# A change to a kernel

A Trainium2 kernel in raw Bass. Each change is traced through the code before it is run; then its result is given, and at the end why.

## The inputs

From the reference program:

~~~python
kernel_name = 'mk_lm_tower_d1_tok_ids1024_r4_5ae3b3'
~~~

The reference program's inputs, by name, type and shape:

~~~text
x: int32 [2, 2048]
L0_tok_U: float32 [25000, 64]
L0_tok_s: float32 [64]
L0_tok_Vt: float32 [64, 256]
L0_attn_keys: float32 [1, 1024, 256]
L0_attn_values: float32 [1, 1024, 256]
L0_attn_Wq_w: float32 [256, 256]
L0_attn_Wq_b: float32 [256]
L0_attn_Wk_w: float32 [256, 256]
L0_attn_Wk_b: float32 [256]
L0_attn_Wv_w: float32 [256, 256]
L0_attn_Wv_b: float32 [256]
L0_ffn_wg: float32 [256, 8]
L0_ffn_W: float32 [8, 256, 256]
L0_ffn_b: float32 [8, 256]
~~~

## The kernel

This version passes the check below. Parts that the changes do not touch are left out, as marked.

~~~python
# ... lines 1 to 5 stand in the diff
ACT = mybir.ActivationFunctionType
AX = mybir.AxisListType
F32 = mybir.dt.float32
BF16 = mybir.dt.bfloat16
I32 = mybir.dt.int32
P = 128
V, R = 25000, 64
H = 256
KC = H // P
B, S, T = 2, 2048, 1024
NH = 16
DH = H // NH
HG = 4
NG = NH // HG
SB = 512
NSB = S // SB
NBLK = B * NG * NSB
TT = T // P
J = 8
TG = P * J
NTG = B * S // TG
E = 8
CAP = B * S // E
EPS = 1e-5
SCALE = float(DH) ** -0.5
PIECES = (0, 0, 0, 1, 1, 2)
KPIECES = (0, 1, 2, 0, 1, 0)
KR = 16 * len(PIECES)
AHEAD = 13
# ... lines 35 to 40 stand in the diff
    def mark(self, ins):
        ins.then_inc(self.sem, 1)
        self.n += 1
        return self.n
    def link(self, ins):
        self.mark(ins)
        self.eng.wait_ge(self.sem, self.n)
def build(nc, x, U, s_rank, Vt, keys, values, Wq_w, Wq_b, Wk_w, Wk_b, Wv_w, Wv_b, wg, We, be, out):
    with ExitStack() as ctx:
        def sb(name, shape, dt=F32):
            return ctx.enter_context(nc.sbuf_tensor(name, shape, dt))
        def sem(name):
            return ctx.enter_context(nc.semaphore(name))
        q_dram = nc.dram_tensor("q_dram", (3, NBLK, HG * DH, SB), BF16).ap()
        k_dram = nc.dram_tensor("k_dram", (3, H, T), BF16).ap()
        a_dram = nc.dram_tensor("a_dram", (NBLK, P, SB), F32).ap()
        xd_dram = nc.dram_tensor("xd_dram", (E * CAP, PAY), F32).ap()
        rd_dram = nc.dram_tensor("rd_dram", (NBLK, HG, SB), F32).ap()
        res = sb("res", [P, NTG, J * H])
        kst = sb("kst", [P, NH * T], BF16)
        qst = sb("qst", [P, 4, HG, SB], BF16)
        vaug = sb("vaug", [P, NG, TT * HG * 32])
        vblk = sb("vblk", [P, TT, HG, 32])
        probs_area = sb("probs_area", [P, 2 * J * PAY])
        probs = probs_area[:, 0:4 * RING * SB].rearrange("p (r s) -> p r s", s=2 * SB)
        acc = sb("acc", [P, 2, SB])
# ... lines 67 to 73 left out
        mrow = sb("mrow", [P, 32], BF16)
        idx = sb("idx", [P, NTG * J], I32)
        srank = sb("srank", [R, 1])
        vt = sb("vt", [R, H])
        bq = sb("bq", [P, KC])
        bk = sb("bk", [P, KC])
        bv = sb("bv", [1, H])
        wgs = sb("wgs", [P, KC, E])
        early = sb("early", [P, 7680])
# ... lines 83 to 89 stand in the diff
        ri = sb("ri", [P, J], I32)
        rt = sb("rt", [P, J])
        rstd = sb("rstd", [P, 2, J])
        eidi = sb("eidi", [P, E], I32)
        eid = sb("eid", [P, E])
        rank8 = sb("rank8", [P, E])
        tidi = sb("tidi", [P, J], I32)
        tid = sb("tid", [P, J])
        lg = sb("lg", [P, J, E])
# ... lines 99 to 110 left out
        sidx = sb("sidx", [P, NTG, J], I32)
        pay_area = sb("pay_area", [P, 2 * J * PAY])
        oidx = sb("oidx", [P, 4, HG], I32)
        empty = sb("empty", [P, 4, HG])
        nmr = sb("nmr", [P, 2, J])
        def view(k):
            return probs[:, 2 * k:2 * k + 2, :].rearrange("p a b -> p (a b)")
        y_v = view(0).rearrange("p (j h) -> p j h", j=J)
        yT_v = view(1).rearrange("p (k t) -> p k t", k=KC)
        q32_v = view(2).rearrange("p (k t) -> p k t", k=KC)
        r_v = view(3).rearrange("p (k t) -> p k t", k=KC)
        kst32 = kst[:, :].bitcast(F32)
        flat = probs[:, :, :].rearrange("p a b -> p (a b)")
        pay = [a[:, n * J * PAY:(n + 1) * J * PAY].rearrange("p (j h) -> p j h", j=J)
               for a in (pay_area, probs_area) for n in range(2)]
        x_load = [p[:, 0:HG] for p in pay]
# ... lines 127 to 132 stand in the diff
        rdb = [early[:, 4608:6656], vaug[:, 0:2].rearrange("p a b -> p (a b)")]
        y2T = [a.rearrange("p (k t) -> p k t", k=KC) for a in
               [rdb[0]] + 3 * [vaug[:, 2:4].rearrange("p a b -> p (a b)")]]
        xe_T = [vaug[:, 2 + n].rearrange("p (c t) -> p c t", c=KC) for n in range(2)]
        we_load = kst32[:, 0:4096].rearrange("p (e c h) -> p e c h", e=E, c=KC)
        we_T = kst32[:, 4096:8192].rearrange("p (e n) -> p e n", e=E)
        flat = res[:, :, :].rearrange("p g n -> p (g n)")
        y_out = flat[:, 0:4096].rearrange("p (e n h) -> p e n h", e=4, n=HG)
        y_sum = flat[:, 4096:6144].rearrange("p (e n h) -> p e n h", e=2, n=HG)
        bb = flat[:, 6144:7168].rearrange("p (e h) -> p e h", e=4)
        we_now = flat[:, 7168:8192].rearrange("p (e n) -> p e n", e=2)
        ps = ctx.enter_context(nc.psum_tensor("ps", [P, 8, 512], F32))
        MAX_BANK, PV_BANK = 3, 7
        EXP_BANK = (0, 1, 2, 1)
        EXP_BACK = (4, 2, 4, 2)
# ... lines 148 to 154 stand in the diff
            lg_shifted ex_ready cnt_ready pre_ready sidx_ready scattered x_loaded0 x_loaded1 x_loaded2 x_loaded3
            xT_ready xT_kept e_ready0 e_ready1 y_free0 y_free1 e_chain y_chain y_out_ready we_kept
            out_stored0 out_stored1 out_stored2 out_stored3 base_stored den_loaded we_loaded rden_ready rden_stored
            h2_ready num_scaled weT_ready weT_kept rstd_ready zset p_chain ohs sp_go pool_go pe_go dve_go""".split()
        sm = {n: sem(n) for n in names}
        def stand(eng, name):
            eng.sem_inc(sm[name], 1)
        block = ctx.enter_context(nc.Block())
        @block.sync
        def _(sp):
            sp.dma_start(idx[:, :].rearrange("p (b h j) -> p b h j", b=B, j=J),
                         x.rearrange("b (h p j) -> p b h j", p=P, j=J)).then_inc(sm["idx_loaded"], 16)
            for n, w in ((1, Wk_w), (0, Wq_w), (2, Wv_w)):
                sp.dma_start(wload[:, n], w.rearrange("(c p) h -> p c h", p=P)).then_inc(sm["w_loaded"], 16)
                if n == 1:
                    sp.dma_start(keys_in, keys.rearrange("o (n p) h -> p (o n) h", p=P)).then_inc(sm["keys_loaded"], 16)
            sp.dma_start(bq[:, :], Wq_b.rearrange("(c p) -> p c", p=P), allow_slow_non_contiguous=True).then_inc(sm["c_loaded"], 16)
            sp.dma_start(bk[:, :], Wk_b.rearrange("(c p) -> p c", p=P), allow_slow_non_contiguous=True).then_inc(sm["c_loaded"], 16)
            sp.dma_start(bv[:, :], Wv_b.rearrange("(o h) -> o h", o=1)).then_inc(sm["c_loaded"], 16)
            sp.dma_start(srank[:, :], s_rank.rearrange("(r o) -> r o", o=1), allow_slow_non_contiguous=True).then_inc(sm["c_loaded"], 16)
            sp.dma_start(vt[:, :], Vt).then_inc(sm["c_loaded"], 16)
            sp.dma_start(wgs[:, :, :], wg.rearrange("(c p) e -> p c e", p=P)).then_inc(sm["c_loaded"], 16)
# ... lines 177 to 183 stand in the diff
                             k_dram[pc].rearrange("(h i) t -> i h t", i=DH)).then_inc(sm["k_stacked"], 16)
            def store_q(g):
                sp.wait_ge(sm["q_split"], g + 2)
                for r in range(3):
                    for c in range(KC):
# ... lines 189 to 196 stand in the diff
                                 q_dram[pc, ds(i, 1)].rearrange("o (j i) s -> (o i) j s", i=DH)
                                 ).then_inc(sm["q_loaded"], 16)
            def load_v(i, half):
                n = HALF_V
                sp.dma_start(vblk[:, 4 * half:4 * half + 4].rearrange("p t j c -> p (t j c)"),
                             vaug[:, ds((i // NSB) % NG, 1), half * n:(half + 1) * n].rearrange("p o n -> p (o n)")
                             ).then_inc(sm["vb_loaded" if half else "va_loaded"], 16)
            def load_m(i):
                sp.wait_ge(sm["mrow_ready"], i + 1)
                for c in range(2):
                    row = qst[KR + c:KR + c + 1, ds(i % 4, 1)].rearrange("p o j (t q s) -> p (o j t) q s", q=4, s=32)
                    for q in range(4):
                        sp.dma_start(row[:, :, q, :], mrow[32 * q + 16 * c:32 * q + 16 * c + 16, :]
                                     ).then_inc(sm["m_loaded"], 16)
# ... lines 211 to 227 stand in the diff
                sp.dma_start(a_dram[ds(i, 1)].rearrange("o p s -> (o p) s"),
                             acc[:, ds(i % 2, 1)].rearrange("p o s -> p (o s)")).then_inc(sm["acc_stored"], 16)
            def block_sp(i, first=False, more_q=True, more=True, mid=None, end=None):
                sp.wait_ge(sm["pv_done"], TT * i)
                load_v(i, 1)
                if not first:
                    store_acc(i - 1)
                if more_q:
                    sp.wait_ge(sm["scores_ready"], HG * TT * i)
                    sp.wait_ge(sm["q_loaded"], 96 * (i + 3))
                    load_q(i + 3)
                if more:
                    load_m(i + 1)
                    if mid:
                        mid()
                    sp.wait_ge(sm["pv_done"], TT * i + 4)
                    load_v(i + 1, 0)
                if end:
                    end()
            block_sp(0, first=True)
# ... lines 248 to 257 stand in the diff
                sp.wait_ge(sm["rden_ready"], b + 1)
                sp.dma_start(rd_dram[n * b:n * (b + 1)].rearrange("n j s -> (n j) s"), rden[64 * b:64 * b + 64]
                             ).then_inc(sm["rden_stored"], 16)
            def load_att(g):
                for q in range(2):
                    for j in range(HG):
                        p0 = 64 * q + DH * j
                        n0 = 8 * g + 4 * q
                        sp.dma_start(num[g % 2][p0:p0 + DH].rearrange("p (n s) -> p n s", n=4),
                                     a_dram[n0:n0 + 4, 32 * j:32 * j + DH].rearrange("n x s -> x n s")
# ... lines 268 to 270 left out
                for q in range(2):
                    for j in range(HG):
                        p0 = 64 * q + DH * j
                        n0 = 8 * g + 4 * q
                        sp.dma_start(rdb[g % 2][p0:p0 + DH].rearrange("p (n s) -> p n s", n=4),
                                     rd_dram[n0:n0 + 4, j].unsqueeze(0).broadcast_to([DH, 4, SB])
                                     ).then_inc(sm[f"att_loaded{g}"], 16)
            def store_base(g):
                sp.wait_ge(sm["h2_ready"], g + 1)
                sp.dma_start(out[g * TG:(g + 1) * TG].rearrange("(p j) h -> p j h", p=P), pay[g][:, :, H:2 * H]
                             ).then_inc(sm["base_stored"], 16)
            def att0():
                store_rden(0)
                load_att(0)
            def att1():
# ... lines 286 to 300 stand in the diff
            sp.wait_ge(sm["lg_ready"], 1)
            load_att(2)
            sp.dma_start(we_load, We.rearrange("e (c p) h -> p e c h", p=P)).then_inc(sm["we_loaded"], 16)
            load_att(3)
            store_base(2)
            store_base(3)
            sp.wait_ge(sm["scattered"], NTG * J * 16)
            def load_expert(e, par):
                sp.dma_start(x_load[par], xd_dram[ds(e * CAP, CAP)].rearrange("(n p) h -> p n h", p=P)
                             ).then_inc(sm[f"x_loaded{par}"], 16)
                sp.dma_start(bb[:, par], be[ds(e, 1)].broadcast_to([P, H])).then_inc(sm[f"x_loaded{par}"], 16)
            sp.wait_ge(sm["base_stored"], NTG * 16)
# ... lines 313 to 318 left out
        def _(pool):
# ... lines 320 to 325 left out
                                       base=0, pattern=[[1, P]], channel_multiplier=-1))
            ch.link(pool.iota(eidi[:, :], [[1, E]], 0, 0))
            ch.link(pool.iota(tidi[:, :], [[1, J]], 1, J))
            ch.link(pool.tensor_copy(identb[:, :], ident[:, :]))
            ch.link(pool.tensor_copy(eid[:, :], eidi[:, :]))
            ch.link(pool.tensor_copy(tid[:, :], tidi[:, :]))
            pool.tensor_scalar(rank8[:, :], eid[:, :], -1.0, float(E), ALU.mult, ALU.add).then_inc(sm["const_made"], 1)
            pool.wait_ge(sm["idx_loaded"], 16)
            for g in range(NTG):
# ... lines 335 to 340 stand in the diff
                pool.dma_start(xd_dram[n * CAP:(n + 1) * CAP, :].rearrange("(p j) h -> p (j h)", p=P), zeros
                               ).then_inc(sm["zeroed"], 16)
            pool.wait_ge(sm["zeroed"], 16 * E)
            for g in range(2):
                pool.wait_ge(sm[f"att_loaded{g}"], 16 * 16)
                pool.tensor_tensor(num[g], num[g], rdb[g], ALU.mult).then_inc(sm["num_scaled"], 1)
                pool.wait_ge(sm["num_scaled"], g + 1)
                pool.tensor_tensor(pay[g][:, :, H:2 * H], res[:, g].rearrange("p (j h) -> p j h", j=J),
                                   num[g].rearrange("p (j h) -> p j h", j=J), ALU.add).then_inc(sm["h2_ready"], 1)
            pool.wait_ge(sm["zeroed"], 16 * E)
            for g in range(NTG):
# ... lines 352 to 356 left out
            pool.wait_ge(sm["base_stored"], 16 * NTG)
            with pool.Fori(0, E // 4) as u:
                for par in range(4):
                    pool.wait_ge(sm["y_out_ready"], 4 * u + par + 1)
                    stand(pool, "pool_go")
                    for n in range(4):
                        pool.indirect_dma_start(
                            out, bass.IndirectOffsetOnAxis(ap=oidx[:, par, n:n + 1], axis=0), y_out[:, par, n], None,
                            bounds_check=B * S - 1, oob_is_err=False).then_inc(sm[f"out_stored{par}"], 16)
# ... lines 366 to 368 left out
        def _(pe):
            pe.wait_ge(sm["w_loaded"], 48)
            pe.wait_ge(sm["const_made"], 1)
            for n, w in enumerate((1, 0, 2)):
                for k in range(KC):
                    for c in range(KC):
                        mm = pe.transpose(ps[:, n, (k * KC + c) * P:(k * KC + c + 1) * P],
                                          wload[:, w, c, k * P:(k + 1) * P], ident[:, :])
                mm.then_inc(sm["wT_ready"], 1)
            def turn_rows(st, src):
                for m in range(4):
                    k, q = m // 2, m % 2
                    if m >= 2:
                        pe.wait_ge(sm["turned_kept"], 4 * st + m - 1)
                    elif st:
                        pe.wait_ge(sm["projected_kept"], 4 * (st - 1) + m + 3)
                    for n in range(4):
                        mm = pe.transpose(ps[:, 6 + m % 2, n * P:(n + 1) * P], src[:, 4 * q + n, k * P:(k + 1) * P], ident[:, :])
                    mm.then_inc(sm["turned"], 1)
            def project(st, w):
                pe.wait_ge(sm["turned_kept"], 4 * st + 4)
                for m in range(4):
                    if m >= 2:
                        pe.wait_ge(sm["projected_kept"], 4 * st + m - 1)
                    if w == 2:
                        for u in range(2):
                            n, o = 2 * m + u, ps[:, 6 + m % 2, u * H:(u + 1) * H]
                            for k in range(KC):
                                pe.matmul(o, yT_v[:, k, n * P:(n + 1) * P], wT[:, 2, k, :], start=(k == 0), stop=False)
                            mm = pe.matmul(o, ones[0:1, :], bv[:, :], start=False, stop=True)
                    else:
                        c, n = m // 2, m % 2
                        for k in range(KC):
                            mm = pe.matmul(ps[:, 6 + m % 2, :], wT[:, w, k, c * P:(c + 1) * P],
                                           yT_v[:, k, n * 512:(n + 1) * 512], start=(k == 0), stop=(k == 1))
                    mm.then_inc(sm["projected"], 1)
            def embed(g):
# ... lines 406 to 408 left out
                for q in range(2):
                    for n in range(4):
                        mm = pe.transpose(ps[0:R, q, n * P:(n + 1) * P], gemb[:, g, 4 * q + n, :], ident[:, :])
# ... lines 412 to 415 left out
                for j in range(J):
                    mm = pe.matmul(ps[:, 2 + j // 2, (j % 2) * H:(j % 2 + 1) * H], uT[:, j * P:(j + 1) * P], vt[:, :],
# ... lines 418 to 427 left out
            pe.wait_ge(sm["c_loaded"], 6 * 16)
            embed(0)
            pe.wait_ge(sm["values_loaded"], 16)
            turn_rows(1, values_in)
            pe.wait_ge(sm["ones_made"], 1)
            project(1, 2)
            for g in range(1, NTG):
                embed(g)
# ... lines 436 to 442 stand in the diff
            def maximum(m, t, gi, u):
                if t == 0 and u == 0:
                    pe.wait_ge(sm["q_loaded"], 96 * (m + 1))
                hg = (m // NSB) % NG
                j, half, st = 2 * (t % 2) + u // 2, u % 2, t // 2
                if not (isinstance(gi, int) and gi == 0):
                    pe.wait_ge(sm["max_done"], 4 * gi + u - 3)
                pe.matmul(ps[:, MAX_BANK + u, :],
                          qst[0:KR, ds(m % 4, 1), j, st * P:(st + 1) * P].rearrange("p o s -> p (o s)"),
                          kst[0:KR, ds((hg * HG + j) * T + half * 512, 512)],
                          start=True, stop=True).then_inc(sm["max_ready"], 1)
            def score(i, t, j):
                hg = (i // NSB) % NG
                n = HG * TT * i + HG * t + j + 1 - EXP_BACK[j]
                if not (isinstance(n, int) and n < 1):
                    pe.wait_ge(sm["exp_done"], n)
                pe.matmul(ps[:, EXP_BANK[j], :], kst[0:KR + 2, ds((hg * HG + j) * T + t * P, P)],
                          qst[0:KR + 2, ds(i % 4, 1), j, :].rearrange("p o s -> p (o s)"),
                          start=True, stop=True).then_inc(sm["scores_ready"], 1)
            def pv(i, t):
                pe.wait_ge(sm["exp_done"], HG * (TT * i + t + 1))
                if t == 0:
                    pe.wait_ge(sm["va_loaded"], 16 * (i + 1))
                    pe.wait_ge(sm["acc_ready"], i)
                if t == 4:
                    pe.wait_ge(sm["vb_loaded"], 16 * (i + 1))
                for j in range(HG):
                    mm = pe.matmul(ps[32 * j:32 * j + 32, PV_BANK, :], vblk[:, t, j, :],
# ... lines 471 to 473 left out
            def block_pe(i, first=False, ahead=TT, extra={}):
                pe.wait_ge(sm["m_loaded"], 128 * (i + 1))
                for t in range(TT):
# ... lines 477 to 479 left out
                    for step in "s0 m0 s1 s2 m1 pv s3 m2 m3".split():
# ... lines 481 to 493 left out
            with pe.Fori(0, (NBLK - 4) // 2) as u:
                for par in range(2):
                    block_pe(2 * u + par + 1)
            block_pe(NBLK - 3)
            block_pe(NBLK - 2, ahead=2 * TT - AHEAD)
            TURN_BANK = ((3, 4, 5, 6), (0, 1, 2, 4), (3, 5, 6, 7), (0, 1, 2, 4))
            def turn_y2(g):
                pe.wait_ge(sm["y2_ready"], g + 1)
                for k in range(KC):
                    for q in range(2):
                        for n in range(4):
                            mm = pe.transpose(ps[:, TURN_BANK[g][2 * k + q], n * P:(n + 1) * P],
                                              pay[g][:, 4 * q + n, k * P:(k + 1) * P], ident[:, :])
                        mm.then_inc(sm["tT_ready"], 1)
            def logits(g):
                pe.wait_ge(sm["tT_kept"], 4 * g + 4)
                for j in range(J):
                    for k in range(KC):
                        mm = pe.matmul(ps[:, TURN_BANK[g][0], j * E:(j + 1) * E], y2T[g][:, k, j * P:(j + 1) * P], wgs[:, k, :],
                                       start=(k == 0), stop=(k == 1))
                mm.then_inc(sm["lg_ready"], 1)
            def prefix(g):
                pe.wait_ge(sm["cnt_ready"], g + 1)
                bank = TURN_BANK[g][0]
                pe.matmul(ps[:, bank, 64:64 + E], upper[:, :], cnt[:, :], start=True, stop=True)
                pe.matmul(ps[:, bank, 80:80 + E], ones[:, :], cnt[:, :], start=True, stop=True).then_inc(sm["pre_ready"], 1)
            def turn_we(experts):
                for e in experts:
                    if e >= 3:
                        pe.wait_ge(sm["weT_kept"], e - 2)
                    for k in range(KC):
                        for c in range(KC):
                            mm = pe.transpose(ps[:, 5 + e % 3, (k * KC + c) * P:(k * KC + c + 1) * P],
                                              we_load[:, e, c, k * P:(k + 1) * P], ident[:, :])
                    mm.then_inc(sm["weT_ready"], 1)
# ... lines 529 to 531 left out
            block_pe(NBLK - 1, ahead=0, extra={1: last_maxima, 4: lambda: logits(0), 7: lambda: prefix(0)})
            pv(NBLK - 1, TT - 1)
            pe.wait_ge(sm["exp_done"], HG * TT * NBLK)
            turn_y2(1)
            logits(1)
            prefix(1)
            pe.wait_ge(sm["acc_ready"], NBLK)
            pe.wait_ge(sm["sidx_ready"], 1)
            turn_y2(2)
# ... lines 541 to 553 stand in the diff
                for par in range(4):
                    e, half = 4 * u + par, par % 2
                    pe.wait_ge(sm[f"y_free{half}"], 2 * u + par // 2 + 1)
                    pe.wait_ge(sm[f"x_loaded{par}"], 32 * u + 32)
                    for k in range(KC):
                        for n in range(4):
                            mm = pe.transpose(ps[:, 2 * half + k, n * P:(n + 1) * P], x_load[par][:, n, k * P:(k + 1) * P],
                                              ident[:, :])
                        mm.then_inc(sm["xT_ready"], 1)
                    pe.wait_ge(sm["we_kept"], e + 1)
                    pe.wait_ge(sm["xT_kept"], 2 * e + 2)
                    for n in range(4):
                        o = ps[:, 4 + 2 * half + n // 2, (n % 2) * H:(n % 2 + 1) * H]
                        for k in range(KC):
# ... lines 568 to 572 left out
        def _(act):
            act.wait_ge(sm["c_loaded"], 6 * 16)
            def keep_turned(st):
                if st:
                    act.wait_ge(sm["projected"], 4 * st)
                for m in range(4):
                    act.wait_ge(sm["turned"], 4 * st + m + 1)
                    act.activation(yT_dst(st, m), ps_turned(st, m), ACT.Copy).then_inc(sm["turned_kept"], 1)
            def yT_dst(st, m):
                k, q = m // 2, m % 2
                if st < 2:
                    return yT_v[:, k, q * 512:(q + 1) * 512]
                return yT_v[:, k].rearrange("p (t j) -> p j t", j=J)[:, 4 * q:4 * q + 4]
# ... lines 586 to 604 stand in the diff
                    act.wait_ge(sm["projected"], 4 + m + 1)
                    for u in range(2):
                        dst = vaug[:, :, :].rearrange("p g (t j c) -> p g t j c", t=TT, j=HG)[:, :, 2 * m + u, :, 0:DH]
                        ins = act.activation(dst, ps[:, 6 + m % 2, u * H:(u + 1) * H].rearrange("p (g j c) -> p g j c", g=NG, j=HG),
                                             ACT.Relu)
                    ins.then_inc(sm["projected_kept"], 1)
            def keep_u(g):
                if g:
                    act.wait_ge(sm["emb_ready"], g)
                for q in range(2):
                    act.wait_ge(sm["uT_ready"], 2 * g + q + 1)
                    act.activation(uT[:, q * 512:(q + 1) * 512], ps[0:R, q, :], ACT.Identity, scale=srank[:, 0:1]
                                   ).then_inc(sm["uT_kept"], 1)
            def norm_rows(g):
                act.wait_ge(sm["prelude_rstd"], g + 1)
                act.wait_ge(sm["turned"], 4 * (g + 1))
                for j in range(J):
                    ins = act.activation(y_v[:, j, :], ps[:, 2 + j // 2, (j % 2) * H:(j % 2 + 1) * H], ACT.Identity,
                                         bias=nmr[:, g % 2, j:j + 1], scale=rstd[:, g % 2, j:j + 1])
                ins.then_inc(sm["y_ready"], 1)
            keep_turned(0)
            keep_projected(0, bk)
            keep_u(0)
            keep_turned(1)
            keep_v()
            norm_rows(0)
# ... lines 631 to 638 stand in the diff
            def exps(i, t, first=False):
                for j in range(HG):
                    act.wait_ge(sm["scores_ready"], HG * (TT * i + t) + j + 1)
                    if not (isinstance(i, int) and i == 0 and t < RING) and j == 0:
                        act.wait_ge(sm["pv_done"], TT * i + t - RING + 1)
                    act.activation(probs[:, 2 * (t % RING) + j // 2, (j % 2) * SB:(j % 2 + 1) * SB],
                                   ps[:, EXP_BANK[j], :], ACT.Exp, scale=SCALE).then_inc(sm["exp_done"], 1)
                    if j == HG - 2 and t == 0 and not first:
                        keep_acc(i - 1)
            def keep_acc(i):
                act.wait_ge(sm["pv_done"], TT * (i + 1))
                if not (isinstance(i, int) and i < 2):
                    act.wait_ge(sm["acc_stored"], 16 * (i - 1))
                act.activation(acc[:, ds(i % 2, 1)].rearrange("p o s -> p (o s)"), ps[:, PV_BANK, :], ACT.Copy
                               ).then_inc(sm["acc_ready"], 1)
            def shares(g):
                act.wait_ge(sm["lg_shifted"], g + 1)
                act.activation(ex[:, :, :], lg[:, :, :], ACT.Exp).then_inc(sm["ex_ready"], 1)
# ... lines 657 to 663 left out
            with act.Fori(1, NBLK // 2 - 1) as u:
                for par in range(2):
                    block_act(2 * u + par)
            block_act(NBLK - 2)
            block_act(NBLK - 1, extra={6: lambda: shares(0)})
            keep_acc(NBLK - 1)
            def norm_act(g):
                act.wait_ge(sm["rstd_ready"], g + 1)
                for j in range(J):
                    ins = act.activation(pay[g][:, j, 0:H], pay[g][:, j, H:2 * H], ACT.Identity,
                                         bias=nmr[:, g % 2, j:j + 1], scale=rstd[:, g % 2, j:j + 1])
                ins.then_inc(sm["y2_ready"], 1)
            def keep_y2(g):
                act.wait_ge(sm["lg_ready"], g)
                for n in range(4):
                    act.wait_ge(sm["tT_ready"], 4 * g + n + 1)
                    act.activation(y2T[g][:, n // 2, (n % 2) * 512:(n % 2 + 1) * 512], ps[:, ((0, 1, 2, 4), (3, 5, 6, 7))[g == 2][n], :],
                                   ACT.Copy).then_inc(sm["tT_kept"], 1)
            def keep_we(experts):
                for e in experts:
                    act.wait_ge(sm["weT_ready"], e + 1)
                    act.activation(we_T[:, e], ps[:, 5 + e % 3], ACT.Copy).then_inc(sm["weT_kept"], 1)
            keep_y2(1)
            shares(1)
# ... lines 688 to 699 stand in the diff
                    act.wait_ge(sm[f"e_ready{half}"], 2 * (2 * u + par // 2))
                    act.activation(we_now[:, half], we_T[:, ds(e, 1)].rearrange("p o n -> p (o n)"), ACT.Copy
                                   ).then_inc(sm["we_kept"], 1)
                    for k in range(KC):
                        act.wait_ge(sm["xT_ready"], 2 * e + k + 1)
                        act.activation(xe_T[half][:, k], ps[:, 2 * half + k], ACT.Copy).then_inc(sm["xT_kept"], 1)
        @block.vector
        def _(dve):
            dve.memset(ones[:, :], 1.0).then_inc(sm["ones_made"], 1)
            for w in range(3):
                dve.wait_ge(sm["wT_ready"], w + 1)
                dve.tensor_copy(wT[:, (1, 0, 2)[w]].rearrange("p c h -> p (c h)"), ps[:, w, :]).then_inc(sm["wT_kept"], 1)
            dve.memset(vaug[:, :, :], 1.0).then_inc(sm["ones_set"], 1)
            dve.memset(base[:, :], 0.0).then_inc(sm["ones_made"], 1)
            early_chain = Chain(dve, sm["n_chain"])
            def rsqrt_steps(link, rstd):
                link(dve.tensor_scalar(std[:, :], mv[:, :, 1], EPS, None, ALU.add))
                link(dve.tensor_scalar(ri[:, :], std[:, :].bitcast(I32), 1, None, ALU.arith_shift_right))
                link(dve.tensor_scalar(rstd.bitcast(I32), ri[:, :], -1.0, float(0x5f3759df), ALU.mult, ALU.add))
                for _ in range(3):
                    link(dve.tensor_tensor(rt[:, :], rstd, rstd, ALU.mult))
                    link(dve.tensor_tensor(rt[:, :], rt[:, :], std[:, :], ALU.mult))
                    link(dve.tensor_scalar(rt[:, :], rt[:, :], -0.5, 1.5, ALU.mult, ALU.add))
# ... lines 723 to 731 stand in the diff
                    early_chain.mark(dve.bn_stats(stats[:, j, :], ps[:, 2 + j // 2, (j % 2) * H:(j % 2 + 1) * H]))
                dve.wait_ge(sm["n_chain"], early_chain.n)
                for j in range(J):
                    early_chain.mark(dve.bn_aggr(mv[:, j, :], stats[:, j, :]))
                dve.wait_ge(sm["n_chain"], early_chain.n)
                rsqrt_steps(early_chain.link, rstd[:, g % 2])
                dve.scalar_tensor_tensor(out=nmr[:, g % 2], in0=mv[:, :, 0], scalar=-1.0, in1=rstd[:, g % 2],
                                         op0=ALU.mult, op1=ALU.mult).then_inc(sm["prelude_rstd"], 1)
                dve.wait_ge(sm["prelude_rstd"], g + 1)
            def add_rows(g):
                dve.wait_ge(sm["y_ready"], g + 1)
                dve.tensor_tensor(res[:, g], ps[:, 2:6, :].rearrange("p b n -> p (b n)"), y_v.rearrange("p j h -> p (j h)"),
                                  ALU.add).then_inc(sm["res_made"], 1)
# ... lines 745 to 756 stand in the diff
                    dve.wait_ge(sm["max_done"], 4 * TT * (m + 1))
                    dve.tensor_tensor(mxb[:, :], mx[:, ds(m % 2, 1), 0, :].rearrange("p o c -> p (o c)"),
                                      mx[:, ds(m % 2, 1), 1, :].rearrange("p o c -> p (o c)"), ALU.max
                                      ).then_inc(sm["max_chain"], 1)
                elif u == 1:
                    dve.wait_ge(sm["max_chain"], 2 * m + 1)
                    dve.tensor_scalar(mpc[:, 0:16], mxb[:, :], -1.0, None, ALU.mult).then_inc(sm["max_chain"], 1)
                elif u == 2:
                    dve.wait_ge(sm["max_chain"], 2 * m + 2)
                    dve.scalar_tensor_tensor(out=mpc[:, 16:32], in0=mxb[:, :], scalar=-1.0, in1=mpc[:, 0:16],
                                             op0=ALU.mult, op1=ALU.subtract).then_inc(sm["mpc_ready"], 1)
# ... lines 768 to 772 left out
            def block_dve(m, first=False, after=None):
                for t in range(TT):
                    for u in range(4):
                        j, half, st = 2 * (t % 2) + u // 2, u % 2, t // 2
                        dve.wait_ge(sm["max_ready"], 4 * (TT * m + t) + u + 1)
                        col = 4 * j + st
                        dve.tensor_reduce(mx[:, ds(m % 2, 1), half, col:col + 1].rearrange("p o c -> p (o c)"),
                                          ps[:, MAX_BANK + u, :], AX.X, ALU.max).then_inc(sm["max_done"], 1)
# ... lines 781 to 786 left out
            with dve.Fori(1, NBLK // 2 - 1) as u2:
                for par in range(2):
                    block_dve(2 * u2 + par)
            def invert0(t):
                if t == 1:
                    dve.wait_ge(sm["den_loaded"], 16)
                if 1 <= t <= 4:
                    dve.reciprocal(rden[0:64, (t - 1) * P:t * P], rden[0:64, (t - 1) * P:t * P]).then_inc(sm["t_chain"], 1)
# ... lines 795 to 797 left out
            block_dve(NBLK - 2, after=invert0)
            block_dve(NBLK - 1)
            for u in range(4):
                combine(NBLK - 1, u)
            n_chain = [4]
            def mark(ins):
                n_chain[0] += 1
                ins.then_inc(sm["t_chain"], 1)
            def settle():
                dve.wait_ge(sm["t_chain"], n_chain[0])
            def link(ins):
                mark(ins)
                settle()
# ... lines 811 to 826 left out
            def norm_dve(g):
                for j in range(J):
                    mark(dve.tensor_scalar(pay[g][:, j, 0:H], pay[g][:, j, H:2 * H], mv[:, j, 0:1], rstd[:, g % 2, j:j + 1],
                                           ALU.subtract, ALU.mult))
# ... lines 831 to 838 left out
            def keep_y2_dve(g):
                dve.wait_ge(sm["num_scaled"], g + 1)
                for n in range(4):
                    dve.wait_ge(sm["tT_ready"], 4 * g + n + 1)
                    dve.tensor_copy(y2T[g][:, n // 2, (n % 2) * 512:(n % 2 + 1) * 512], ps[:, TURN_BANK[g][n], :]
# ... lines 844 to 846 left out
            def shift_logits(g):
                bank = TURN_BANK[g][0]
                dve.wait_ge(sm["lg_ready"], g + 1)
                lps = ps[:, bank, 0:J * E].rearrange("p (j e) -> p j e", j=J)
                link(dve.tensor_reduce(c1[:, :], lps, AX.X, ALU.max))
                dve.tensor_tensor(lg[:, :, :], lps, bj(c1), ALU.subtract).then_inc(sm["lg_shifted"], 1)
            def route(g):
# ... lines 854 to 867 left out
                link(dve.tensor_tensor(loc[:, 0, :], ps[:, bank, 64:64 + E], base[:, :], ALU.add))
                for j in range(1, J):
                    link(dve.tensor_tensor(loc[:, j, :], loc[:, j - 1, :], oh[:, j - 1, :], ALU.add))
                link(dve.tensor_tensor(base[:, :], ps[:, bank, 80:80 + E], base[:, :], ALU.add))
                link(dve.tensor_tensor(loc[:, :, :], loc[:, :, :], oh[:, :, :], ALU.mult))
                link(dve.tensor_reduce(c2[:, :], loc[:, :, :], AX.X, ALU.add))
                link(dve.tensor_scalar(kept[:, :], c2[:, :], float(CAP), None, ALU.is_lt))
                mark(dve.tensor_tensor(pay[g][:, :, 2 * H], c1[:, :], kept[:, :], ALU.mult))
                mark(dve.tensor_copy(pay[g][:, :, 2 * H + 1], tid[:, :]))
                link(dve.scalar_tensor_tensor(out=slot[:, :], in0=c3[:, :], scalar=float(CAP), in1=c2[:, :],
                                              op0=ALU.mult, op1=ALU.add))
                link(dve.tensor_scalar(c2[:, :], kept[:, :], float(-2 * E * CAP), float(2 * E * CAP), ALU.mult, ALU.add))
                dve.tensor_tensor(sidx[:, g], slot[:, :], c2[:, :], ALU.add).then_inc(sm["sidx_ready"], 1)
                link(dve.tensor_scalar(tid[:, :], tid[:, :], float(TG), None, ALU.add))
            statistics(0)
            norm_dve(0)
            statistics(1)
            keep_y2_dve(0)
# ... lines 886 to 892 stand in the diff
            residual(2)
            statistics(2)
            rstd_for_act(2)
            residual(3)
            statistics(3)
            rstd_for_act(3)
            shift_logits(2)
            route(2)
            shift_logits(3)
            route(3)
            dve.wait_ge(sm["scattered"], 16 * NTG * J)
            dve.sem_inc(sm["y_free0"], 1)
            dve.sem_inc(sm["y_free1"], 1)
            with dve.Fori(0, E // 4) as u:
                for par in range(4):
# ... lines 908 to 911 left out
                    dve.tensor_scalar(empty[:, par], tok, 0.0, float(2 * B * S), ALU.is_equal, ALU.mult).then_inc(sm["e_chain"], 1)
# ... lines 913 to 915 left out
                    for n in range(2):
                        dve.wait_ge(sm[f"e_ready{half}"], 2 * (2 * u + par // 2) + n + 1)
                        dve.tensor_tensor(y_sum[:, half, 2 * n:2 * n + 2],
                                          ps[:, 4 + 2 * half + n].rearrange("p (n h) -> p n h", n=2),
# ... lines 920 to 931 left out
def kernel(**inputs):
    import numpy as _np
    import concourse.bacc as _bacc
    from concourse import mybir as _mybir
    from concourse.bass_utils import run_bass_kernel_spmd as _run
# ... lines 937 to 942 left out
    args.append(nc.dram_tensor("out_h", (B * S, H), _mybir.dt.float32, kind="ExternalOutput").ap())
    build(nc, *args)
    r = _run(nc, [arrays], core_ids=[0])
    return r.results[0]["out_h"].reshape(B, S, H)
~~~

## The check

Each version is built for the chip and then run in the instruction-level simulator with its race detector on. The run must end, and the outputs must be finite and agree with the reference within bounds. A version can fail by a data race, a semaphore race, a deadlock, NaN or inf, wrong values, a read of memory that it has not written, or a refusal by the build. The simulator fills memory that was never written with NaN and refuses most reads of bytes that still belong to an earlier tile.

## Change 1, to the kernel above

~~~diff
--- before.py
+++ after.py
@@ -1,5 +1,6 @@
 from contextlib import ExitStack
 import concourse.bass as bass
+import numpy as np
 from concourse import mybir
 from concourse.bass import ds
 ALU = mybir.AluOpType
@@ -35,6 +36,7 @@
 PAY = 2 * H + 2
 LAST = NBLK * TT
 RING = 4
+ONE_ONE = float(np.array([0x3F803F80], np.uint32).view(np.float32)[0])
 class Chain:
     def __init__(self, eng, sem):
         self.eng, self.sem, self.n = eng, sem, 0
@@ -83,7 +85,6 @@
         wload = early[:, 0:1536].rearrange("p (w c h) -> p w c h", w=3, c=KC)
         wT = early[:, 1536:3072].rearrange("p (w c h) -> p w c h", w=3, c=KC)
         uT = early[0:R, 3072:4096]
-        pieces = early[:, 4608:7680].bitcast(BF16).rearrange("p (r c t) -> p r c t", r=3, c=KC)
         stats = sb("stats", [P, J, 6])
         mv = sb("mv", [P, J, 2])
         std = sb("std", [P, J])
@@ -127,6 +128,10 @@
         zeros = pay_area[:, 0:HG * PAY]
         gemb = pay_area[:, HG * PAY:HG * PAY + NTG * J * R].rearrange("p (g j r) -> p g j r", g=NTG, j=J)
         keys_in = y_v
+        q32 = [q32_v, r_v]
+        pieces = [early[:, 4608:7680], pay_area[:, 2 * HG * PAY:2 * HG * PAY + 3072]]
+        pieces = [a.bitcast(BF16).rearrange("p (r c t) -> p r c t", r=3, c=KC) for a in pieces]
+        SLOT = (0, None, 1, 0, 1, 0)
         values_in = pay_area[:, 2 * HG * PAY:2 * HG * PAY + J * H].rearrange("p (j h) -> p j h", j=J)
         num = [early[:, 0:2048], early[:, 2048:4096]]
         rden = early[:, 4096:4608]
@@ -148,7 +153,7 @@
         names = """w_loaded c_loaded keys_loaded values_loaded idx_loaded const_made wT_ready wT_kept
             rows_gathered0 rows_gathered1 rows_gathered2 rows_gathered3 uT_ready uT_kept emb_ready
             prelude_rstd y_ready res_made turned turned_kept projected projected_kept q_split pieces_stored
-            k_stacked ones_set ones_made n_chain q_pieces_stored
+            k_stacked ones_set ones_row_set ones_made n_chain q_stored0 q_stored1 q_stored2 q_stored3
             q_loaded va_loaded vb_loaded scores_ready exp_done pv_done max_ready max_done max_chain
             mpc_ready mrow_ready m_loaded acc_ready acc_stored
             zeroed att_loaded0 att_loaded1 att_loaded2 att_loaded3 t_chain y2_ready tT_ready tT_kept lg_ready
@@ -177,7 +182,7 @@
             sp.dma_start(values_in, values.rearrange("o (n p) h -> p (o n) h", p=P)).then_inc(sm["values_loaded"], 16)
             sp.wait_ge(sm["q_split"], 1)
             for r in range(3):
-                sp.dma_start(k_dram[r].rearrange("(c p) t -> p c t", p=P), pieces[:, r]).then_inc(sm["pieces_stored"], 16)
+                sp.dma_start(k_dram[r].rearrange("(c p) t -> p c t", p=P), pieces[0][:, r]).then_inc(sm["pieces_stored"], 16)
             sp.wait_ge(sm["pieces_stored"], 48)
             for r, pc in enumerate(KPIECES):
                 sp.dma_start(kst[16 * r:16 * r + 16, :].rearrange("p (h t) -> p h t", h=NH),
@@ -189,8 +194,8 @@
                         for hh in range(2):
                             n0 = (g // 2) * 16 + (g % 2) * 2 + (2 * c + hh) * 4
                             sp.dma_start(q_dram[r, n0:n0 + 2].rearrange("n p s -> p n s"),
-                                         pieces[64 * hh:64 * hh + 64, r, c].rearrange("p (n s) -> p n s", n=2)
-                                         ).then_inc(sm["q_pieces_stored"], 16)
+                                         pieces[SLOT[g + 2]][64 * hh:64 * hh + 64, r, c].rearrange("p (n s) -> p n s", n=2)
+                                         ).then_inc(sm[f"q_stored{g}"], 16)
             def load_q(i):
                 for r, pc in enumerate(PIECES):
                     sp.dma_start(qst[16 * r:16 * r + 16, ds(i % 4, 1)].rearrange("p o j s -> p (o j) s"),
@@ -211,17 +216,19 @@
             HALF_V = 4 * HG * 32
             store_q(0)
             store_q(1)
-            sp.wait_ge(sm["q_pieces_stored"], 2 * 12 * 16)
+            for g in range(2):
+                sp.wait_ge(sm[f"q_stored{g}"], 12 * 16)
             for i in range(3):
                 load_q(i)
                 if i < 2:
                     sp.wait_ge(sm["q_loaded"], 96 * (i + 1))
             store_q(2)
             store_q(3)
-            sp.wait_ge(sm["ones_set"], 2)
+            sp.wait_ge(sm["ones_row_set"], 1)
             sp.wait_ge(sm["projected_kept"], 8)
             load_v(0, 0)
-            sp.wait_ge(sm["q_pieces_stored"], NTG * 12 * 16)
+            for g in range(2, NTG):
+                sp.wait_ge(sm[f"q_stored{g}"], 12 * 16)
             load_m(0)
             def store_acc(i):
                 sp.wait_ge(sm["acc_ready"], i + 1)
@@ -248,10 +255,9 @@
             with sp.Fori(0, (NBLK - 6) // 2) as u:
                 for par in range(2):
                     block_sp(2 * u + par + 1)
-            def load_den(b):
-                n = NBLK // B
-                sp.wait_ge(sm["acc_stored"], 16 * n * (b + 1))
-                sp.dma_start(rden[64 * b:64 * b + 64], a_dram[n * b:n * (b + 1)].rearrange("n (j y) s -> (n j) y s", j=HG)[:, DH]
+            def load_den(lo, hi):
+                sp.wait_ge(sm["acc_stored"], 16 * hi)
+                sp.dma_start(rden[HG * lo:HG * hi], a_dram[lo:hi].rearrange("n (j y) s -> (n j) y s", j=HG)[:, DH]
                              ).then_inc(sm["den_loaded"], 16)
             def store_rden(b):
                 n = NBLK // B
@@ -286,15 +292,18 @@
                 sp.wait_ge(sm["vb_loaded"], 16 * (NBLK - 2))
                 load_att(1)
             def bases():
+                load_den(NBLK // B, NBLK - 1)
                 store_base(0)
                 store_base(1)
             block_sp(NBLK - 5)
-            block_sp(NBLK - 4, end=lambda: load_den(0))
+            block_sp(NBLK - 4, end=lambda: load_den(0, NBLK // B))
             block_sp(NBLK - 3, more_q=False, mid=att0, end=att1)
             block_sp(NBLK - 2, more_q=False)
             block_sp(NBLK - 1, more_q=False, more=False, end=bases)
+            sp.wait_ge(sm["acc_ready"], NBLK)
+            sp.dma_start(rden[P - HG:P], acc[DH:P:32, (NBLK - 1) % 2]).then_inc(sm["den_loaded"], 16)
             store_acc(NBLK - 1)
-            load_den(1)
+            sp.wait_ge(sm["acc_stored"], 16 * NBLK)
             sp.wait_ge(sm["pv_done"], TT * NBLK)
             sp.wait_ge(sm["num_scaled"], 2)
             store_rden(1)
@@ -335,6 +344,8 @@
                 for j in range(J):
                     pool.indirect_dma_start(gemb[:, g, j], None, U, bass.IndirectOffsetOnAxis(ap=idx[:, g * J + j:g * J + j + 1], axis=0)
                                             ).then_inc(sm[f"rows_gathered{g}"], 16)
+            pool.wait_ge(sm["const_made"], 1)
+            pool.memset(kst32[KR:KR + 32, :], ONE_ONE).then_inc(sm["ones_row_set"], 1)
             pool.wait_ge(sm["zset"], 1)
             pool.wait_ge(sm["k_stacked"], 6 * 16)
             for n in range(E):
@@ -436,7 +447,7 @@
                 token_group(g - 1)
             token_group(NTG - 1)
             pe.wait_ge(sm["k_stacked"], 6 * 16)
-            pe.wait_ge(sm["ones_set"], 2)
+            pe.wait_ge(sm["ones_row_set"], 1)
             pe.wait_ge(sm["res_made"], NTG)
             pe.wait_ge(sm["projected_kept"], 4 * (NTG + 2))
             pe.wait_ge(sm["const_made"], 1)
@@ -541,13 +552,13 @@
             logits(2)
             pe.wait_ge(sm["we_loaded"], 16)
             turn_we((0, 1, 2))
+            prefix(2)
             pe.wait_ge(sm["sidx_ready"], 2)
             turn_y2(3)
             logits(3)
-            prefix(2)
-            turn_we((3, 4, 5))
+            turn_we((3, 4))
             prefix(3)
-            turn_we((6, 7))
+            turn_we((5, 6, 7))
             pe.wait_ge(sm["weT_kept"], E)
             pe.wait_ge(sm["sidx_ready"], NTG)
             with pe.Fori(0, E // 4) as u:
@@ -586,19 +597,19 @@
             def ps_turned(st, m):
                 src = ps[:, 6 + m % 2, :]
                 return src if st < 2 else src.rearrange("p (j t) -> p j t", j=4)
-            def keep_projected(st, bias):
-                if st:
-                    act.wait_ge(sm["q_split"], max(st - 1, 1))
-                    if st == 2:
+            def keep_projected(st, bias, chunks=range(4)):
+                if st > 2 and chunks[0] == 0:
+                    act.wait_ge(sm["q_split"], st - 2)
+                    if st == 3:
                         act.wait_ge(sm["pieces_stored"], 48)
                     else:
-                        act.wait_ge(sm["q_pieces_stored"], 12 * 16 * (st - 2))
-                for m in range(4):
+                        act.wait_ge(sm[f"q_stored{st - 4}"], 12 * 16)
+                for m in chunks:
                     c, n = m // 2, m % 2
                     act.wait_ge(sm["projected"], 4 * st + m + 1)
-                    act.activation(q32_v[:, c, n * 512:(n + 1) * 512], ps[:, 6 + m % 2, :], ACT.Relu, bias=bias[:, c:c + 1])
-                    act.activation(pieces[:, 0, c, n * 512:(n + 1) * 512], ps[:, 6 + m % 2, :], ACT.Relu, bias=bias[:, c:c + 1]
-                                   ).then_inc(sm["projected_kept"], 1)
+                    act.activation(q32[SLOT[st]][:, c, n * 512:(n + 1) * 512], ps[:, 6 + m % 2, :], ACT.Relu, bias=bias[:, c:c + 1])
+                    act.activation(pieces[SLOT[st]][:, 0, c, n * 512:(n + 1) * 512], ps[:, 6 + m % 2, :], ACT.Relu,
+                                   bias=bias[:, c:c + 1]).then_inc(sm["projected_kept"], 1)
             def keep_v():
                 act.wait_ge(sm["ones_set"], 1)
                 for m in range(4):
@@ -631,8 +642,9 @@
             for g in range(1, NTG):
                 keep_u(g)
                 keep_turned(g + 1)
-                keep_projected(g + 1, bq)
+                keep_projected(g + 1, bq, range(0, 2))
                 norm_rows(g)
+                keep_projected(g + 1, bq, range(2, 4))
             keep_turned(NTG + 1)
             keep_projected(NTG + 1, bq)
             act.wait_ge(sm["q_split"], NTG + 1)
@@ -688,12 +700,11 @@
             norm_act(2)
             keep_y2(2)
             keep_we((0, 1, 2))
+            shares(2)
             norm_act(3)
             keep_y2(3)
-            shares(2)
-            keep_we((3, 4, 5))
             shares(3)
-            keep_we((6, 7))
+            keep_we((3, 4, 5, 6, 7))
             with act.Fori(0, E // 4) as u:
                 for par in range(4):
                     e, half = 4 * u + par, par % 2
@@ -723,9 +734,10 @@
                     link(dve.tensor_tensor(rstd, rstd, rt[:, :], ALU.mult))
             def split(st):
                 dve.wait_ge(sm["projected_kept"], 4 * st + 4)
-                early_chain.link(dve.tensor_tensor(r_v, q32_v, pieces[:, 0], ALU.subtract))
-                early_chain.link(dve.tensor_copy(pieces[:, 1], r_v))
-                dve.tensor_tensor(pieces[:, 2], r_v, pieces[:, 1], ALU.subtract).then_inc(sm["q_split"], 1)
+                v, pc = q32[SLOT[st]], pieces[SLOT[st]]
+                early_chain.link(dve.tensor_tensor(v, v, pc[:, 0], ALU.subtract))
+                early_chain.link(dve.tensor_copy(pc[:, 1], v))
+                dve.tensor_tensor(pc[:, 2], v, pc[:, 1], ALU.subtract).then_inc(sm["q_split"], 1)
             def row_statistics(g):
                 dve.wait_ge(sm["emb_ready"], g + 1)
                 for j in range(J):
@@ -745,12 +757,13 @@
             split(0)
             dve.memset(zeros, 0.0).then_inc(sm["zset"], 1)
             row_statistics(0)
-            dve.memset(kst[KR:KR + 32, :], 1.0).then_inc(sm["ones_set"], 1)
             add_rows(0)
             for g in range(1, NTG):
                 row_statistics(g)
+                if g > 1:
+                    split(g)
                 add_rows(g)
-                split(g + 1)
+            split(NTG)
             split(NTG + 1)
             def combine(m, u):
                 if u == 0:
@@ -886,7 +899,7 @@
             norm_dve(1)
             shift_logits(0)
             route(0)
-            dve.wait_ge(sm["den_loaded"], 32)
+            dve.wait_ge(sm["den_loaded"], 48)
             dve.reciprocal(rden[64:P], rden[64:P]).then_inc(sm["rden_ready"], 1)
             shift_logits(1)
             route(1)
~~~

### Trace

1. Hunks in order.
 - Imports and `ONE_ONE`: numpy, and the float with bits 0x3F803F80.
 - Buffers: `q32 = [q32_v, r_v]`; a second `pieces` at `pay_area[4112:7184]`; `SLOT`.
 - Names: `ones_row_set`, and `q_stored0..3` for `q_pieces_stored`.
 - SP: `k_dram` stores, `store_q` and its waits; `load_v(0, 0)` waits on `ones_row_set`.
 - SP: `load_den(lo, hi)`, called from `bases`; a direct DMA `acc` to `rden[124:128]`.
 - Pool: fp32 memset of `kst32[96:128]`. PE waits on it.
 - PE tail: `prefix(2)` earlier; `turn_we` regrouped.
 - ACT: `keep_projected` in chunks around `norm_rows`; tail reordered.
 - DVE: in-place `split`, kst memset gone, splits later, `den_loaded` 48.

2. Ones rows. Both halves of 0x3F803F80 are bf16 1.0. kst has 16·1024 bf16 = 8192 fp32 per partition, so the memset covers rows 96 to 127 whole; K stacking fills rows 0 to 95. GpSimd writes SBUF, which is legal. The reader `kst[0:KR + 2...]` on PE follows `pe.wait_ge(sm["ones_row_set"], 1)`. The later `we_load` over kst is issued after `lg_ready` from PE, downstream of that wait.

3. The removed wait `ones_set` 2 also covered the vaug memset for `load_v(0, 0)`. Does SP still see it? `projected_kept` 8 counts four of stage 0 and four of `keep_v`, and `keep_v` starts with `act.wait_ge(sm["ones_set"], 1)`. The ordering holds through ACT.

4. Slot space. HG·PAY = 2056. gemb spans 2056 to 4104; `pieces[1]` spans 4112 to 7184 of 8224. 3072 fp32 are 6144 bf16 = 3·2·1024. It overlaps `values_in`. The first write, stage 2, waits `projected` 9; PE issues stage 1's transposes of `values_in` before that matmul, and matmuls complete in program order, so the values have been read. Later `pay[1]` is written by Pool after `att_loaded1`, issued by SP after its waits on `q_stored2` and `q_stored3`.

5. Slot reuse. Splits run in order 0, 2, 3, 4, 5, giving `q_split` 1 to 5. Stage 3 (slot 0) waits `q_split` 1 and `pieces_stored` 48, the K stores. Stage 4 (slot 1) waits `q_split` 2, split(2), and `q_stored0`, whose stores read `pieces[SLOT[2]]` = slot 1. Stage 5 waits 3 and `q_stored1`, slot 0. Each `store_q` makes 3·2·2 = 12 DMAs on its own semaphore, so 192 means all landed. The second chunk call skips these waits but follows the first on ACT. In-place subtraction in `v` replaces scratch `r_v`, and every dependent step is linked; the address patterns of output and input are identical.

6. Could the interleaving deadlock? First trip, g=1: ACT keeps stage 2 chunks 0 and 1 (`projected_kept` 9, 10), which lets PE's m=2 and m=3 run. `norm_rows(1)` needs `prelude_rstd` 2; DVE's `row_statistics(1)` follows `add_rows(0)` and needs embed(1), issued before token_group(0). Then chunks 2 and 3 reach 12.
 g=2: DVE runs `row_statistics(2)`, then split(2) at `projected_kept` 12, already reached. `norm_rows(2)` needs `prelude_rstd` 3, given before the split.
 g=3: stage 4 waits `q_split` 2 and `q_stored0`; SP's store_q(0) needs only `q_split` 2. `row_statistics(3)` precedes split(3), which needs 16, already reached. Last, stage 5 waits `q_split` 3; split(3) precedes `add_rows(3)` and waits on nothing later. No cycle appears.

7. Does the earlier `norm_rows(g)` overwrite `y_v` too soon? Its own wait, `turned` 4(g+1), is one stage short of the needed transposes. But ACT has just run `keep_turned(g + 1)`, whose last wait is `turned` 4(g+1)+4: 12 for g=1. The DVE reader `add_rows(g-1)` precedes the `prelude_rstd` that admits the write. Projection banks are 6 and 7, row banks 2 to 5, so the interleave shares no bank; PE's next turn into 6 and 7 waits `projected_kept` 11 and 12.

8. Denominators. NBLK = 32. `load_den(0, 16)` fills rows 0 to 63 as before. `load_den(16, 31)` fills rows 64 to 123 with 60 rows; `block_sp(31)` has issued store_acc(30), and 496 is exactly all 31 stores. The third DMA reads partitions 16, 48, 80, 112 of slot 31 % 2 = 1, four rows into 124 to 127, after `acc_ready` 32. Those match `a_dram` rows 32j+16. No later write to acc is printed.

9. Can the second load satisfy DVE's `den_loaded` 16 early? SP's `store_rden(0)` in block 29 waits `rden_ready` 1, which follows that DVE wait; the second load comes in block 31. The final 48 needs all three DMAs. Their producers wait on nothing after that DVE wait: the bases need `h2_ready` from Pool, fed by `load_att(0)` and `load_att(1)`.

10. The strided source `acc[DH:P:32, ...]` steps partitions in dim 0. The Trainium skill has DMA take the partition from dim 0 and confines the exactly-one-row rule to compute engines; it does not say that a DMA refuses a step of 32 there. The slice holds ceil(112/32) = 4 rows, matching the destination.

11. PE tail. `prefix(2)` waits `cnt_ready` 3: route(2) needs `ex_ready` 3 from shares(2), now ahead of norm_act(3) on ACT; shares(2) needs shift_logits(2), which needs logits(2), already issued. Residual and statistics of group 3 come first on DVE; lines 811 to 826 and 831 to 838 are left out, so their waits stay unseen. Then `turn_y2(3)`, keep_y2(3), logits(3), shift_logits(3), shares(3), route(3), prefix(3) chain forward. turn_we(3, 4) needs `weT_kept` 1 and 2, already given; e=6 needs 4, from keep_we(3) after shares(3), which does not need prefix(3). Bank 3 for prefix(2) is idle after shift_logits(2); turn_we uses 5 to 7. `lg` is rewritten only after route(2) has taken the shares, and `ex` only after `lg_shifted` 4.

12. No fault is found in the printed lines. The riskiest new access is the slot-1 overlay on `values_in` and its reuse, closed by `projected` 9 and `act.wait_ge(sm[f"q_stored{st - 4}"], 12 * 16)`. What remains open is the strided-partition DMA and the unseen DVE tail waits. The forecast is a pass.

Verdict before the run: it passes the check (chance of passing: 80 in 100).

### Result

The version passed the check.

## Why change 1 passed

A near version failed with a semaphore race:

~~~text
SemaphoreRace: SP (I-89) increments semaphore 129:q_pieces_stored from 192 to 208 and is not ordered after Activation (I-4011)'s wait for it >= 192, which can be met by SP (I-76) (incremented it to 16), SP (I-77) (incremented it to 32), SP (I-78) (incremented it to 48), SP (I-79) (incremented it to 64), SP (I-80) (incremented it to 80), SP (I-81) (incremented it to 96), SP (I-82) (incremented it to 112), SP (I-83) (incremented it to 128), SP (I-84) (incremented it to 144), SP (I-85) (incremented it to 160), SP (I-86) (incremented it to 176), SP (I-87) (incremented it to 192) and also by SP (I-77) (incremented it to 32), SP (I-78) (incremented it to 48), SP (I-79) (incremented it to 64), SP ( [cut]
~~~

From that version to this one:

~~~diff
--- before.py
+++ after.py
@@ -154,5 +154,5 @@
             rows_gathered0 rows_gathered1 rows_gathered2 rows_gathered3 uT_ready uT_kept emb_ready
             prelude_rstd y_ready res_made turned turned_kept projected projected_kept q_split pieces_stored
-            k_stacked ones_set ones_row_set ones_made n_chain q_pieces_stored
+            k_stacked ones_set ones_row_set ones_made n_chain q_stored0 q_stored1 q_stored2 q_stored3
             q_loaded va_loaded vb_loaded scores_ready exp_done pv_done max_ready max_done max_chain
             mpc_ready mrow_ready m_loaded acc_ready acc_stored
@@ -196,5 +196,5 @@
                             sp.dma_start(q_dram[r, n0:n0 + 2].rearrange("n p s -> p n s"),
                                          pieces[SLOT[g + 2]][64 * hh:64 * hh + 64, r, c].rearrange("p (n s) -> p n s", n=2)
-                                         ).then_inc(sm["q_pieces_stored"], 16)
+                                         ).then_inc(sm[f"q_stored{g}"], 16)
             def load_q(i):
                 for r, pc in enumerate(PIECES):
@@ -217,5 +217,6 @@
             store_q(0)
             store_q(1)
-            sp.wait_ge(sm["q_pieces_stored"], 2 * 12 * 16)
+            for g in range(2):
+                sp.wait_ge(sm[f"q_stored{g}"], 12 * 16)
             for i in range(3):
                 load_q(i)
@@ -227,5 +228,6 @@
             sp.wait_ge(sm["projected_kept"], 8)
             load_v(0, 0)
-            sp.wait_ge(sm["q_pieces_stored"], NTG * 12 * 16)
+            for g in range(2, NTG):
+                sp.wait_ge(sm[f"q_stored{g}"], 12 * 16)
             load_m(0)
             def store_acc(i):
@@ -602,5 +604,5 @@
                         act.wait_ge(sm["pieces_stored"], 48)
                     else:
-                        act.wait_ge(sm["q_pieces_stored"], 12 * 16 * (st - 3))
+                        act.wait_ge(sm[f"q_stored{st - 4}"], 12 * 16)
                 for m in chunks:
                     c, n = m // 2, m % 2
~~~

The place most likely to break is the reuse of slot 1. Stage 4 on ACT overwrites the pieces that `store_q(0)` still reads, and `act.wait_ge(sm[f"q_stored{st - 4}"], 12 * 16)` guards it.

The near version counted every group on `q_pieces_stored`. At stage 4 it waited for `12 * 16 * (st - 3)`, which is 192. By then `split(3)` may have given `q_split` 3, so `store_q(1)` can be in flight. The message shows I-76 to I-87 reaching 192 and I-89 taking it to 208 unordered with I-4011's wait. Group 1's increments could therefore make up the count while a group 0 store is unfinished.

The rule comes from the message. The Trainium skill's DMA page gives the mechanism: two DMAs in flight on one semaphore can satisfy the first one's count early. With one semaphore per group, 192 is reached only when all 12 of that group's stores have landed.

The kernel before the change also shared the semaphore, but its single buffer protected it. Stage 3 itself waited for 192, and `store_q(1)` needs `q_split` 3, which follows stage 3.

The trace in hindsight. The forecast was right. Step 5 decided it: 12 DMAs "on its own semaphore, so 192 means all landed", with slots and groups matched for stages 4 and 5. It did not say why a shared count fails once two slots exist.

The recounts agree: `projected_kept` 9 to 12, 60 denominator rows, 496, and `weT_kept` 4 for e = 6.

The pass settles step 10's doubt for build and simulator: the source stepping 32 partitions is accepted and read correctly. On a chip it is not run. Step 11's unseen DVE waits raised no error. Steps 9 and 11 rested partly on left-out lines: where `rden_ready` is first raised, and the tail's waits.

To carry over. When a single buffer becomes two slots, recheck each wait on a semaphore that successive groups of DMAs share: the next group can now be in flight at the wait, and its increments can fill the count.
